# Replacing the three per-layer evacuation semaphores with one running counter, and dropping the scalar engine's wait on the pooled reductions

A Trainium2 kernel in raw Bass, reviewed for correctness before it was run.

## The reference

~~~python
import numpy as np
import jax
import jax.numpy as jnp
def _softmax(x, axis=-1):
    return jax.nn.softmax(x, axis=axis)
def _gelu(x):
    return jax.nn.gelu(x, approximate=True)
def _silu(x):
    return jax.nn.silu(x)
def _sigmoid(x):
    return jax.nn.sigmoid(x)
def _layernorm(x, axis=-1, eps=1e-05):
    m = jnp.mean(x, axis=axis, keepdims=True)
    v = jnp.var(x, axis=axis, keepdims=True)
    return (x - m) / jnp.sqrt(v + eps)
def _scatter_add(tgt, idx, src, axis=0):
    return tgt.at[idx].add(src)
def _segment_sum(src, seg, n):
    return jax.ops.segment_sum(src, seg, n)
kernel_name = 'mk_dlrm_tower_d1_rec_r8_613f3c'
def setup_inputs(seed: int=0):
    np.random.seed(seed)
    _w = jnp.asarray
    def _rec_inputs():
        import jax
        import jax.numpy as jnp
        _tk = jax.random.key(seed)
        dense_ctx = jax.random.normal(jax.random.fold_in(_tk, 190), (2048, 16), jnp.float32)
        ids = jnp.stack([jax.random.randint(jax.random.fold_in(_tk, 200 + f), (2048,), 0, v, jnp.int32) for f, v in enumerate([12500, 125000, 1250, 1250, 1000, 1250, 1250, 1000, 12500, 1250, 1250, 1000, 12500, 1000, 1250, 12500, 12500, 125000, 1000, 12500, 1000, 1250, 1000, 125000, 12500, 12500, 1000, 1000, 1250, 1000, 125000, 1000])], axis=1)
        tbl_0 = 0.05 * jax.random.normal(jax.random.fold_in(_tk, 500 + 0), (12500, 16), jnp.float32)
        tbl_1 = 0.05 * jax.random.normal(jax.random.fold_in(_tk, 500 + 1), (125000, 16), jnp.float32)
        tbl_2 = 0.05 * jax.random.normal(jax.random.fold_in(_tk, 500 + 2), (1250, 16), jnp.float32)
        tbl_3 = 0.05 * jax.random.normal(jax.random.fold_in(_tk, 500 + 3), (1250, 16), jnp.float32)
        tbl_4 = 0.05 * jax.random.normal(jax.random.fold_in(_tk, 500 + 4), (1000, 16), jnp.float32)
        tbl_5 = 0.05 * jax.random.normal(jax.random.fold_in(_tk, 500 + 5), (1250, 16), jnp.float32)
        tbl_6 = 0.05 * jax.random.normal(jax.random.fold_in(_tk, 500 + 6), (1250, 16), jnp.float32)
        tbl_7 = 0.05 * jax.random.normal(jax.random.fold_in(_tk, 500 + 7), (1000, 16), jnp.float32)
        tbl_8 = 0.05 * jax.random.normal(jax.random.fold_in(_tk, 500 + 8), (12500, 16), jnp.float32)
        tbl_9 = 0.05 * jax.random.normal(jax.random.fold_in(_tk, 500 + 9), (1250, 16), jnp.float32)
        tbl_10 = 0.05 * jax.random.normal(jax.random.fold_in(_tk, 500 + 10), (1250, 16), jnp.float32)
        tbl_11 = 0.05 * jax.random.normal(jax.random.fold_in(_tk, 500 + 11), (1000, 16), jnp.float32)
        tbl_12 = 0.05 * jax.random.normal(jax.random.fold_in(_tk, 500 + 12), (12500, 16), jnp.float32)
        tbl_13 = 0.05 * jax.random.normal(jax.random.fold_in(_tk, 500 + 13), (1000, 16), jnp.float32)
        tbl_14 = 0.05 * jax.random.normal(jax.random.fold_in(_tk, 500 + 14), (1250, 16), jnp.float32)
        tbl_15 = 0.05 * jax.random.normal(jax.random.fold_in(_tk, 500 + 15), (12500, 16), jnp.float32)
        tbl_16 = 0.05 * jax.random.normal(jax.random.fold_in(_tk, 500 + 16), (12500, 16), jnp.float32)
        tbl_17 = 0.05 * jax.random.normal(jax.random.fold_in(_tk, 500 + 17), (125000, 16), jnp.float32)
        tbl_18 = 0.05 * jax.random.normal(jax.random.fold_in(_tk, 500 + 18), (1000, 16), jnp.float32)
        tbl_19 = 0.05 * jax.random.normal(jax.random.fold_in(_tk, 500 + 19), (12500, 16), jnp.float32)
        tbl_20 = 0.05 * jax.random.normal(jax.random.fold_in(_tk, 500 + 20), (1000, 16), jnp.float32)
        tbl_21 = 0.05 * jax.random.normal(jax.random.fold_in(_tk, 500 + 21), (1250, 16), jnp.float32)
        tbl_22 = 0.05 * jax.random.normal(jax.random.fold_in(_tk, 500 + 22), (1000, 16), jnp.float32)
        tbl_23 = 0.05 * jax.random.normal(jax.random.fold_in(_tk, 500 + 23), (125000, 16), jnp.float32)
        tbl_24 = 0.05 * jax.random.normal(jax.random.fold_in(_tk, 500 + 24), (12500, 16), jnp.float32)
        tbl_25 = 0.05 * jax.random.normal(jax.random.fold_in(_tk, 500 + 25), (12500, 16), jnp.float32)
        tbl_26 = 0.05 * jax.random.normal(jax.random.fold_in(_tk, 500 + 26), (1000, 16), jnp.float32)
        tbl_27 = 0.05 * jax.random.normal(jax.random.fold_in(_tk, 500 + 27), (1000, 16), jnp.float32)
        tbl_28 = 0.05 * jax.random.normal(jax.random.fold_in(_tk, 500 + 28), (1250, 16), jnp.float32)
        tbl_29 = 0.05 * jax.random.normal(jax.random.fold_in(_tk, 500 + 29), (1000, 16), jnp.float32)
        tbl_30 = 0.05 * jax.random.normal(jax.random.fold_in(_tk, 500 + 30), (125000, 16), jnp.float32)
        tbl_31 = 0.05 * jax.random.normal(jax.random.fold_in(_tk, 500 + 31), (1000, 16), jnp.float32)
        _rk = jax.random.fold_in(_tk, 7)
        W_top1 = 0.0693375 * jax.random.normal(jax.random.fold_in(_tk, 801), (208, 512), jnp.float32)
        W_top2 = 0.0441942 * jax.random.normal(jax.random.fold_in(_tk, 802), (512, 256), jnp.float32)
        W_top3 = 0.0625 * jax.random.normal(jax.random.fold_in(_tk, 803), (256, 1), jnp.float32)
        b_top1 = jnp.zeros((512,), jnp.float32)
        b_top2 = jnp.zeros((256,), jnp.float32)
        return (dense_ctx, ids, tbl_0, tbl_1, tbl_2, tbl_3, tbl_4, tbl_5, tbl_6, tbl_7, tbl_8, tbl_9, tbl_10, tbl_11, tbl_12, tbl_13, tbl_14, tbl_15, tbl_16, tbl_17, tbl_18, tbl_19, tbl_20, tbl_21, tbl_22, tbl_23, tbl_24, tbl_25, tbl_26, tbl_27, tbl_28, tbl_29, tbl_30, tbl_31, W_top1, b_top1, W_top2, b_top2, W_top3)
    dense_ctx, ids, tbl_0, tbl_1, tbl_2, tbl_3, tbl_4, tbl_5, tbl_6, tbl_7, tbl_8, tbl_9, tbl_10, tbl_11, tbl_12, tbl_13, tbl_14, tbl_15, tbl_16, tbl_17, tbl_18, tbl_19, tbl_20, tbl_21, tbl_22, tbl_23, tbl_24, tbl_25, tbl_26, tbl_27, tbl_28, tbl_29, tbl_30, tbl_31, W_top1, b_top1, W_top2, b_top2, W_top3 = _rec_inputs()
    def _L0_rec_setup():
        import jax, jax.numpy as jnp
        import numpy as np
        B, M, D = (2048, 32, 16)
        LAYERS = [64, 64, 64]
        key = jax.random.key(seed)
        ks = jax.random.split(key, 4)
        inp = {'embeddings': jax.random.normal(ks[0], (B, M, D), dtype=jnp.float32)}
        hk_1 = M
        for i, hk in enumerate(LAYERS):
            scale = (2.0 / (M * hk_1 + hk)) ** 0.5
            inp[f'W{i}'] = jax.random.normal(ks[i + 1], (M, hk_1, hk), dtype=jnp.float32) * scale
            hk_1 = hk
        return inp
    _L0_rec_all = _L0_rec_setup()
    _L0_rec_in = {k: v for k, v in _L0_rec_all.items() if k in ('W0', 'W1', 'W2')}
    del _L0_rec_all
    return {'dense_ctx': dense_ctx, 'ids': ids, 'tbl_0': tbl_0, 'tbl_1': tbl_1, 'tbl_2': tbl_2, 'tbl_3': tbl_3, 'tbl_4': tbl_4, 'tbl_5': tbl_5, 'tbl_6': tbl_6, 'tbl_7': tbl_7, 'tbl_8': tbl_8, 'tbl_9': tbl_9, 'tbl_10': tbl_10, 'tbl_11': tbl_11, 'tbl_12': tbl_12, 'tbl_13': tbl_13, 'tbl_14': tbl_14, 'tbl_15': tbl_15, 'tbl_16': tbl_16, 'tbl_17': tbl_17, 'tbl_18': tbl_18, 'tbl_19': tbl_19, 'tbl_20': tbl_20, 'tbl_21': tbl_21, 'tbl_22': tbl_22, 'tbl_23': tbl_23, 'tbl_24': tbl_24, 'tbl_25': tbl_25, 'tbl_26': tbl_26, 'tbl_27': tbl_27, 'tbl_28': tbl_28, 'tbl_29': tbl_29, 'tbl_30': tbl_30, 'tbl_31': tbl_31, 'W_top1': W_top1, 'b_top1': b_top1, 'W_top2': W_top2, 'b_top2': b_top2, 'W_top3': W_top3, 'L0_rec_W0': _L0_rec_in['W0'], 'L0_rec_W1': _L0_rec_in['W1'], 'L0_rec_W2': _L0_rec_in['W2']}
def reference(dense_ctx, ids, tbl_0, tbl_1, tbl_2, tbl_3, tbl_4, tbl_5, tbl_6, tbl_7, tbl_8, tbl_9, tbl_10, tbl_11, tbl_12, tbl_13, tbl_14, tbl_15, tbl_16, tbl_17, tbl_18, tbl_19, tbl_20, tbl_21, tbl_22, tbl_23, tbl_24, tbl_25, tbl_26, tbl_27, tbl_28, tbl_29, tbl_30, tbl_31, W_top1, b_top1, W_top2, b_top2, W_top3, L0_rec_W0, L0_rec_W1, L0_rec_W2):
    import jax
    import jax.numpy as jnp
    def _L0_rec_ref(embeddings, W0, W1, W2):
        import jax, jax.numpy as jnp
        import numpy as np
        B, M, D = (2048, 32, 16)
        LAYERS = [64, 64, 64]
        x0 = embeddings
        xk = x0
        outs = []
        for W in (W0, W1, W2):
            xk = jax.nn.relu(jnp.einsum('bmd,bhd,mhk->bkd', x0, xk, W))
            outs.append(jnp.sum(xk, axis=2))
        return jnp.concatenate(outs, axis=1)
    e = jnp.stack([tbl_0[ids[:, 0]], tbl_1[ids[:, 1]], tbl_2[ids[:, 2]], tbl_3[ids[:, 3]], tbl_4[ids[:, 4]], tbl_5[ids[:, 5]], tbl_6[ids[:, 6]], tbl_7[ids[:, 7]], tbl_8[ids[:, 8]], tbl_9[ids[:, 9]], tbl_10[ids[:, 10]], tbl_11[ids[:, 11]], tbl_12[ids[:, 12]], tbl_13[ids[:, 13]], tbl_14[ids[:, 14]], tbl_15[ids[:, 15]], tbl_16[ids[:, 16]], tbl_17[ids[:, 17]], tbl_18[ids[:, 18]], tbl_19[ids[:, 19]], tbl_20[ids[:, 20]], tbl_21[ids[:, 21]], tbl_22[ids[:, 22]], tbl_23[ids[:, 23]], tbl_24[ids[:, 24]], tbl_25[ids[:, 25]], tbl_26[ids[:, 26]], tbl_27[ids[:, 27]], tbl_28[ids[:, 28]], tbl_29[ids[:, 29]], tbl_30[ids[:, 30]], tbl_31[ids[:, 31]]], axis=1)
    z = _L0_rec_ref(e, L0_rec_W0, L0_rec_W1, L0_rec_W2)
    z = z.reshape(z.shape[0], -1)
    h = jnp.concatenate([z, dense_ctx], axis=1)
    h = jnp.maximum(h @ W_top1 + b_top1, 0.0)
    h = jnp.maximum(h @ W_top2 + b_top2, 0.0)
    y = h @ W_top3
    return y
_drawn_inputs = setup_inputs
def setup_inputs(seed=0):
    import zlib
    import numpy as np
    out = dict(_drawn_inputs(seed))
    spreads = {'b_top1': (0.0, 2.0), 'b_top2': (0.0, 0.8)}
    factors = {'tbl_0': 8.0,
     'tbl_1': 8.0,
     'tbl_2': 8.0,
     'tbl_3': 8.0,
     'tbl_4': 8.0,
     'tbl_5': 8.0,
     'tbl_6': 8.0,
     'tbl_7': 8.0,
     'tbl_8': 8.0,
     'tbl_9': 8.0,
     'tbl_10': 8.0,
     'tbl_11': 8.0,
     'tbl_12': 8.0,
     'tbl_13': 8.0,
     'tbl_14': 8.0,
     'tbl_15': 8.0,
     'tbl_16': 8.0,
     'tbl_17': 8.0,
     'tbl_18': 8.0,
     'tbl_19': 8.0,
     'tbl_20': 8.0,
     'tbl_21': 8.0,
     'tbl_22': 8.0,
     'tbl_23': 8.0,
     'tbl_24': 8.0,
     'tbl_25': 8.0,
     'tbl_26': 8.0,
     'tbl_27': 8.0,
     'tbl_28': 8.0,
     'tbl_29': 8.0,
     'tbl_30': 8.0,
     'tbl_31': 8.0,
     'L0_rec_W0': 3.589,
     'L0_rec_W1': 8.0,
     'L0_rec_W2': 8.0,
     'dense_ctx': 7.431}
    for name, (base, spread) in spreads.items():
        noise = np.random.default_rng([zlib.crc32(name.encode()), seed]).standard_normal(out[name].shape)
        drawn = base * np.exp(spread * noise) if base else spread * noise
        out[name] = jnp.asarray(drawn.astype(out[name].dtype))
    for name, factor in factors.items():
        out[name] = (out[name] * factor).astype(out[name].dtype)
    return out
~~~

## The kernel before

This version passed the check below.

~~~python
import concourse.bass as bass
from concourse import mybir
from contextlib import ExitStack
BATCH, FIELDS, DIM, HID = 2048, 32, 16, 64
P = 128
BLOCK = P
BLOCKS = BATCH // BLOCK
BANK = 512
GROUP_D = BANK // BLOCK
GROUPS = DIM // GROUP_D
STEP = 2 * BANK
STEPS_PER_BLOCK = GROUPS // 2
COLS = DIM * BLOCK
FIELD_GROUP = P // DIM
FIELD_GROUPS = FIELDS // FIELD_GROUP
SCRATCH_DMAS = 2
DUP = 2 * FIELDS
DELTAS = [(1, 2), (2, 4), (9, 2), (0, 4), (16, 4)]
SYMMETRIC = 3
T0 = len(DELTAS)
T1 = FIELDS // 2
LOAD = 4
LOADS = T1 // LOAD
assert LOAD == 4
POOL_EVERY = 4
POOL_TILES = [j for j in range(T1) if j % POOL_EVERY == POOL_EVERY - 1]
DVE_TILES = [j for j in range(T1) if j % POOL_EVERY != POOL_EVERY - 1]
NV, NP = len(DVE_TILES), len(POOL_TILES)
RING_V, RING_0, RING_P = 6, 2, NP
EARLY = 20
LATE = FIELDS - EARLY
TOP1, TOP2 = 512, 256
Z_COLS = 3 * HID
CHUNK = BANK
def odd_tiles(j):
    return (j + 1) // 2
def build(nc, dense_t, ids, tables, w0a, w0b, w1, w2, w_top1, b_top1, w_top2, b_top2, w_top3, out):
    F32, I32 = mybir.dt.float32, mybir.dt.int32
    ALU, ACT, AX = mybir.AluOpType, mybir.ActivationFunctionType, mybir.AxisListType
    scratch = nc.dram_tensor("x0_rows", (BLOCKS, DUP, COLS), F32, kind="Internal")
    def x0_rows(block, row, column, pattern):
        return bass.AP(scratch, block * (DUP * COLS) + (row * COLS + column), pattern)
    ctx = ExitStack()
    with ctx:
        def sb(name, shape, dt=F32):
            return ctx.enter_context(nc.sbuf_tensor(name, shape, dt))
        def pb(name, shape, dt=F32):
            return ctx.enter_context(nc.psum_tensor(name, shape, dt))
        def sem(name):
            return ctx.enter_context(nc.semaphore(name))
        ident = sb("ident", [P, P])
        fold = sb("fold", [P, HID])
        w0 = sb("w0", [P, T0, HID])
        w0_mirror = sb("w0_mirror", [P, SYMMETRIC, HID])
        wk = [sb("w1_sb", [P, T1, HID]), sb("w2_sb", [P, T1, HID])]
        wt1 = sb("wt1", [P, 2, TOP1])
        wt2 = sb("wt2", [P, TOP1 // P, TOP2])
        wt3 = sb("wt3", [P, TOP2 // P, 1])
        bt1 = sb("bt1", [P, TOP1 // P])
        bt2 = sb("bt2", [P, TOP2 // P])
        idx_first = sb("idx_first", [P, FIELDS], I32)
        idx_early = sb("idx_early", [P, EARLY], I32)
        idx_late = sb("idx_late", [P, LATE], I32)
        emb = sb("emb", [P, FIELDS, DIM])
        x0t = sb("x0t", [P, FIELD_GROUPS, BLOCK])
        x0_quad = sb("x0_quad", [P, STEP])
        x0_rot = sb("x0_rot", [P, T0, STEP])
        spread = sb("spread", [P, T1, STEP])
        xs = [sb("x1_sb", [P, STEP]), sb("x2_sb", [P, STEP])]
        z0 = sb("z0", [P, RING_0, STEP])
        zv = sb("zv", [P, RING_V, STEP])
        zp = sb("zp", [P, RING_P, STEP])
        act_out = [sb(f"act_out{n}", [P, STEPS_PER_BLOCK * GROUP_D, BLOCK]) for n in range(3)]
        pooled = sb("pooled", [P, 3, BATCH])
        top_z = spread[:, 0:1, :].rearrange("p a (t n) -> p (a t) n", t=2)
        top_h1 = spread[:, 1:3, :].rearrange("p a (t n) -> p (a t) n", t=2)
        top_h2 = spread[:, 3:4, :].rearrange("p a (t n) -> p (a t) n", t=2)
        top_y = spread[0:1, 4:6, :].rearrange("p a n -> p (a n)")
        dense = spread[:, 6:8, :].rearrange("p a n -> p (a n)")
        acc = [pb("acc0", [P, BANK]), pb("acc1", [P, BANK])]
        xp = [pb("x1_ps", [P, STEP]), pb("x2_ps", [P, STEP])]
        pt = pb("pt", [P, FIELD_GROUPS, BLOCK])
        top_ps = pb("top_ps", [P, BANK])
        w_in = sem("w_in")
        idx_first_in, idx_early_in, idx_late_in = sem("idx_first_in"), sem("idx_early_in"), sem("idx_late_in")
        first_gathered, early_gathered, late_gathered = sem("first_gathered"), sem("early_gathered"), sem("late_gathered")
        scratch_written = sem("scratch_written")
        quad_in = sem("quad_in")
        rot_in = [sem(f"rot_in{t}") for t in range(T0)]
        full_in = [sem(f"full_in{g}") for g in range(LOADS)]
        half_in = [sem(f"half_in{g}") for g in range(LOADS)]
        dense_in = sem("dense_in")
        out_written = sem("out_written")
        ident_ready, fold_ready, w0_ready = sem("ident_ready"), sem("fold_ready"), sem("w0_ready")
        transposed, x0t_ready = sem("transposed"), sem("x0t_ready")
        spread_ready = sem("spread_ready")
        z0_ready, zv_ready, zp_ready = sem("z0_ready"), sem("zv_ready"), sem("zp_ready")
        z0_used, zv_used, zp_used = sem("z0_used"), sem("zv_used"), sem("zp_used")
        xp_ready = [sem("x1_ps_ready"), sem("x2_ps_ready")]
        xs_ready = [sem("x1_sb_ready"), sem("x2_sb_ready")]
        act_ready = [sem(f"act_ready{n}") for n in range(3)]
        pooled_ready = [sem(f"pooled_ready{n}") for n in range(3)]
        fold_done, top_z_ready = sem("fold_done"), sem("top_z_ready")
        h1_done, h1_ready = sem("h1_done"), sem("h1_ready")
        h2_done, h2_ready = sem("h2_done"), sem("h2_ready")
        y_done, y_ready = sem("y_done"), sem("y_ready")
        LAST = BLOCKS - 1
        block = ctx.enter_context(nc.Block())
        @block.sync
        def _(sp):
            def load_operands0(b, h, step):
                sp.wait_ge(z0_ready, step * T0)
                sp.dma_start(x0_quad[:, :], x0_rows(b, 0, h * STEP, [[COLS, FIELDS], [0, 4], [1, STEP]])
                             ).then_inc(quad_in, 16)
                for t, (first, by) in enumerate(DELTAS):
                    sp.dma_start(x0_rot[:, t, :],
                                 x0_rows(b, first, h * STEP, [[COLS, FIELDS], [by * COLS, 4], [1, STEP]])
                                 ).then_inc(rot_in[t], 16)
            def load_spread(b, h, g):
                for odd in range(2):
                    rows = HID // 2 if odd else HID
                    for field in range(2):
                        j = LOAD * g + odd
                        sp.dma_start(spread[HID * field:HID * field + rows, j:j + LOAD - 1:2, :],
                                     x0_rows(b, 2 * j + field, h * STEP,
                                             [[0, rows], [4 * COLS, LOAD // 2], [1, STEP]])
                                     ).then_inc((half_in if odd else full_in)[g], 16)
            def write_scratch(b):
                for half in range(2):
                    sp.dma_start(x0_rows(b, half * FIELDS, 0, [[BLOCK, P], [FIELD_GROUP * COLS, FIELD_GROUPS], [1, BLOCK]]),
                                 x0t[:, :, :]).then_inc(scratch_written, 16)
            ids_b = ids.rearrange("(n p) f -> n p f", p=BLOCK)
            sp.dma_start(idx_first[:, :], ids_b[0, :, :]).then_inc(idx_first_in, 16)
            sp.dma_start(idx_early[:, :], ids_b[1, :, 0:EARLY]).then_inc(idx_early_in, 16)
            sp.dma_start(idx_late[:, :], ids_b[1, :, EARLY:FIELDS]).then_inc(idx_late_in, 16)
            for dst, src in ((w0[:, :, :], w0a), (w0_mirror[:, :, :], w0b), (wk[0][:, :, :], w1),
                             (wk[1][:, :, :], w2), (wt1[:, 0, :], w_top1[0:P, :]),
                             (wt1[0:Z_COLS + DIM - P, 1, :], w_top1[P:Z_COLS + DIM, :]),
                             (wt2[:, :, :], w_top2.rearrange("(t p) n -> p t n", p=P)),
                             (wt3[:, 0, :], w_top3[0:P, :]), (wt3[:, 1, :], w_top3[P:2 * P, :]),
                             (bt1[:, :], b_top1), (bt2[:, :], b_top2)):
                sp.dma_start(dst, src).then_inc(w_in, 16)
            sp.wait_ge(x0t_ready, 1)
            write_scratch(0)
            sp.wait_ge(scratch_written, 16 * SCRATCH_DMAS)
            load_operands0(0, 0, 0)
            for g in range(LOADS):
                load_spread(0, 0, g)
            load_operands0(0, 1, 1)
            def half(i, h, last=False, more=True):
                s = 2 * i + h
                nb, nh = (i, 1) if h == 0 else (i + 1, 0)
                if h == 1 and not last:
                    load_operands0(i + 1, 1, 2 * i + 3)
                if not (last and h == 1):
                    for g in range(LOADS):
                        sp.wait_ge(zp_used, NP * (2 * s + 1) + (g + 1))
                        load_spread(nb, nh, g)
                        if h == 0 and g == 0 and more:
                            sp.wait_ge(early_gathered, 16 * EARLY * (i + 1))
                            sp.dma_start(idx_early[:, :], ids_b[i + 2, :, 0:EARLY]).then_inc(idx_early_in, 16)
                if h == 0 and not last:
                    sp.wait_ge(x0t_ready, i + 2)
                    write_scratch(i + 1)
                    if more:
                        sp.wait_ge(late_gathered, 16 * LATE * (i + 1))
                        sp.dma_start(idx_late[:, :], ids_b[i + 2, :, EARLY:FIELDS]).then_inc(idx_late_in, 16)
                    sp.wait_ge(scratch_written, 16 * SCRATCH_DMAS * (i + 2))
                    load_operands0(i + 1, 0, 2 * i + 2)
            with sp.Fori(0, LAST - 1) as i:
                half(i, 0)
                half(i, 1)
            half(LAST - 1, 0, more=False)
            half(LAST - 1, 1, more=False)
            half(LAST, 0, last=True, more=False)
            sp.wait_ge(zp_used, NP * 4 * BLOCKS)
            sp.dma_start(dense[Z_COLS - P:Z_COLS - P + DIM, :], dense_t).then_inc(dense_in, 16)
            for c in range(BATCH // CHUNK):
                sp.wait_ge(y_ready, c + 1)
                sp.dma_start(out[:, c * CHUNK:(c + 1) * CHUNK], top_y[:, c * CHUNK:(c + 1) * CHUNK]
                             ).then_inc(out_written, 16)
            sp.wait_ge(out_written, 16 * (BATCH // CHUNK))
        @block.gpsimd
        def _(pool):
            def gather(f, idx, gathered):
                nc.gpsimd.indirect_dma_start(emb[:, f, :], None, tables[f],
                                             bass.IndirectOffsetOnAxis(ap=idx, axis=0)).then_inc(gathered, 16)
            def early(f):
                gather(f, idx_early[:, f:f + 1], early_gathered)
            def late(f):
                gather(EARLY + f, idx_late[:, f:f + 1], late_gathered)
            def product(layer, run, k):
                nc.gpsimd.tensor_tensor(out=zp[:, k, :], in0=spread[:, POOL_TILES[k], :], in1=xs[layer - 1][:, :],
                                        op=ALU.mult).then_inc(zp_ready, 1)
            nc.gpsimd.memset(ident[:, :], 0.0).then_inc(ident_ready, 1)
            nc.gpsimd.memset(fold[:, :], 0.0).then_inc(fold_ready, 1)
            pool.wait_ge(ident_ready, 1)
            nc.gpsimd.affine_select(out=ident[:, :], in_=ident[:, :], compare_op=ALU.not_equal, fill=1.0, base=0,
                                    pattern=[[-1, P]], channel_multiplier=1).then_inc(ident_ready, 1)
            pool.wait_ge(idx_first_in, 16)
            for f in range(FIELDS):
                gather(f, idx_first[:, f:f + 1], first_gathered)
            for n, base in enumerate((0, -HID)):
                pool.wait_ge(fold_ready, n + 1)
                nc.gpsimd.affine_select(out=fold[:, :], in_=fold[:, :], compare_op=ALU.not_equal, fill=1.0, base=base,
                                        pattern=[[-1, HID]], channel_multiplier=1).then_inc(fold_ready, 1)
            pool.wait_ge(idx_early_in, 16)
            pool.wait_ge(idx_late_in, 16)
            pool.wait_ge(transposed, 1)
            for f in range(EARLY - NP):
                early(f)
            pool.wait_ge(xs_ready[0], 1)
            for k in range(NP):
                pool.wait_ge(spread_ready, odd_tiles(POOL_TILES[k]))
                product(1, 0, k)
                early(EARLY - NP + k)
            def half(i, h, last=False, more=True):
                s = 2 * i + h
                if h == 0 and not last:
                    for f in range(LATE - NP):
                        late(f)
                if h == 1 and more:
                    for f in range(NP, EARLY - 2 * NP):
                        early(f)
                for k in range(NP):
                    if h == 0 and not last:
                        late(LATE - NP + k)
                    if h == 1 and more:
                        early(EARLY - 2 * NP + k)
                    if k == 0:
                        pool.wait_ge(xs_ready[1], s + 1)
                    pool.wait_ge(zp_used, NP * (2 * s) + k + 1)
                    product(2, 2 * s + 1, k)
                if last and h == 1:
                    return
                pool.wait_ge(xs_ready[0], s + 2)
                for k in range(NP):
                    pool.wait_ge(zp_used, NP * (2 * s + 1) + k + 1)
                    if h == 0 and more and k == 1:
                        pool.wait_ge(transposed, i + 2)
                        pool.wait_ge(idx_early_in, 16 * (i + 2))
                    if h == 1 and more and k == NP - 1:
                        pool.wait_ge(idx_late_in, 16 * (i + 2))
                    pool.wait_ge(spread_ready, T1 // 2 * (s + 1) + odd_tiles(POOL_TILES[k]))
                    product(1, 2 * s + 2, k)
                    if h == 0 and more and k > 0:
                        if k == 1:
                            early(0)
                        early(k)
                    if h == 1 and more:
                        early(EARLY - NP + k)
            with pool.Fori(0, LAST - 1) as i:
                half(i, 0)
                half(i, 1)
            half(LAST - 1, 0, more=False)
            half(LAST - 1, 1, more=False)
            half(LAST, 0, last=True, more=False)
            half(LAST, 1, last=True, more=False)
        @block.vector
        def _(dve):
            dve.wait_ge(w_in, 16 * 11)
            nc.vector.tensor_tensor(out=w0[:, 0:SYMMETRIC, :], in0=w0[:, 0:SYMMETRIC, :], in1=w0_mirror[:, :, :],
                                    op=ALU.add).then_inc(w0_ready, 1)
            def layer0(step, parity):
                dve.wait_ge(quad_in, 16 * (step + 1))
                for t in range(T0):
                    dve.wait_ge(rot_in[t], 16 * (step + 1))
                    if not (isinstance(step, int) and step * T0 + t < RING_0):
                        dve.wait_ge(z0_used, step * T0 + (t + 1 - RING_0))
                    nc.vector.tensor_tensor(out=z0[:, (parity * T0 + t) % RING_0, :], in0=x0_quad[:, :],
                                            in1=x0_rot[:, t, :], op=ALU.mult).then_inc(z0_ready, 1)
            def layer(number, step, run):
                dve.wait_ge(xp_ready[number - 1], step + 1)
                for k, j in enumerate(DVE_TILES):
                    if not (isinstance(run, int) and run * NV + k < RING_V):
                        dve.wait_ge(zv_used, run * NV + (k + 1 - RING_V))
                    if number == 1 and j % 2:
                        dve.wait_ge(spread_ready, step * (T1 // 2) + odd_tiles(j))
                    elif number == 1:
                        dve.wait_ge(full_in[j // LOAD], 32 * (step + 1))
                    nc.vector.tensor_tensor(out=zv[:, k % RING_V, :], in0=xp[number - 1][:, :], in1=spread[:, j, :],
                                            op=ALU.mult).then_inc(zv_ready, 1)
            def pool_dims(n, i):
                dve.wait_ge(act_ready[n], 2 * i + 2)
                nc.vector.tensor_reduce(out=pooled[:, n, bass.ds(i * BLOCK, BLOCK)],
                                        in_=act_out[n][:, :, :].rearrange("p d b -> p b d"),
                                        axis=AX.X, op=ALU.add).then_inc(pooled_ready[n], 1)
            layer0(0, 0)
            layer(1, 0, 0)
            def body(i, last=False):
                layer0(2 * i + 1, 1)
                layer(2, 2 * i, 4 * i + 1)
                layer(1, 2 * i + 1, 4 * i + 2)
                pool_dims(0, i)
                if not last:
                    layer0(2 * i + 2, 0)
                layer(2, 2 * i + 1, 4 * i + 3)
                pool_dims(1, i)
                if not last:
                    layer(1, 2 * i + 2, 4 * i + 4)
                pool_dims(2, i)
            with dve.Fori(0, LAST) as i:
                body(i)
            body(LAST, last=True)
        @block.scalar
        def _(act):
            def copy_x0t(b):
                act.wait_ge(transposed, b + 1)
                if not (isinstance(b, int) and b == 0):
                    act.wait_ge(scratch_written, 16 * SCRATCH_DMAS * b)
                nc.scalar.activation(x0t[:, :, :], pt[:, :, :], ACT.Copy).then_inc(x0t_ready, 1)
            def spread_halves(step, g):
                act.wait_ge(half_in[g], 32 * (step + 1))
                for j in range(LOAD * g + 1, LOAD * g + LOAD, 2):
                    for q in (0, HID):
                        ins = nc.scalar.activation(spread[q + 32:q + 64, j, :], spread[q:q + 32, j, :], ACT.Copy)
                    ins.then_inc(spread_ready, 1)
            def evacuate(n, step, bank, consumed, count, i, h):
                act.wait_ge(consumed, count)
                if n < 2:
                    for operand, ready in ((xp[n], xp_ready[n]), (xs[n], xs_ready[n])):
                        for ab in range(2):
                            for dst in (0, HID):
                                ins = nc.scalar.activation(operand[dst:dst + HID, ab * BANK:(ab + 1) * BANK],
                                                           acc[bank][HID * ab:HID * ab + HID, :], ACT.Relu)
                        ins.then_inc(ready, 1)
                act.wait_ge(pooled_ready[n], i)
                nc.scalar.activation(act_out[n][:, h * GROUP_D:(h + 1) * GROUP_D, :],
                                     acc[bank][:, :].rearrange("p (d b) -> p d b", d=GROUP_D),
                                     ACT.Relu).then_inc(act_ready[n], 1)
            copy_x0t(0)
            spread_halves(0, 0)
            evacuate(0, 0, 0, z0_used, T0, 0, 0)
            for g in range(1, LOADS):
                spread_halves(0, g)
            def half(i, h, last=False):
                s = 2 * i + h
                end = last and h == 1
                evacuate(1, s, (1 + 3 * h) % 2, zp_used, NP * (2 * s + 1), i, h)
                if not end:
                    evacuate(0, s + 1, (2 + 3 * h) % 2, z0_used, T0 * (s + 2), i + h, 1 - h)
                    for g in range(LOADS - 1):
                        spread_halves(s + 1, g)
                    if h == 0 and not last:
                        copy_x0t(i + 1)
                evacuate(2, s, (3 + 3 * h) % 2, zp_used, NP * (2 * s + 2), i, h)
                if not end:
                    spread_halves(s + 1, LOADS - 1)
            with act.Fori(0, LAST) as i:
                half(i, 0)
                half(i, 1)
            half(LAST, 0, last=True)
            half(LAST, 1, last=True)
            act.wait_ge(zp_used, NP * 4 * BLOCKS)
            act.wait_ge(dense_in, 16)
            for c in range(BATCH // CHUNK):
                cs = slice(c * CHUNK, (c + 1) * CHUNK)
                rows = Z_COLS - P
                act.wait_ge(fold_done, c + 1)
                if c > 0:
                    act.wait_ge(h1_done, c * (TOP1 // P))
                nc.scalar.activation(top_z[:, 0, :], acc[0][:, :], ACT.Copy)
                nc.scalar.activation(top_z[0:rows, 1, :], acc[1][0:rows, :], ACT.Copy)
                nc.scalar.activation(top_z[rows:rows + DIM, 1, :], dense[rows:rows + DIM, cs], ACT.Copy
                                     ).then_inc(top_z_ready, 1)
                for t in range(TOP1 // P):
                    act.wait_ge(h1_done, c * (TOP1 // P) + t + 1)
                    if c > 0 and t == 0:
                        act.wait_ge(h2_done, c * (TOP2 // P))
                    nc.scalar.activation(top_h1[:, t, :], xp[t // 2][:, (t % 2) * BANK:(t % 2 + 1) * BANK],
                                         ACT.Relu, bias=bt1[:, t:t + 1]).then_inc(h1_ready, 1)
                for t in range(TOP2 // P):
                    act.wait_ge(h2_done, c * (TOP2 // P) + t + 1)
                    if c > 0 and t == 0:
                        act.wait_ge(y_done, c)
                    nc.scalar.activation(top_h2[:, t, :], [top_ps, pt][t][:, :] if t == 0 else
                                         pt[:, :, :].rearrange("p g b -> p (g b)"),
                                         ACT.Relu, bias=bt2[:, t:t + 1]).then_inc(h2_ready, 1)
                act.wait_ge(y_done, c + 1)
                nc.scalar.activation(top_y[0:1, cs], top_ps[0:1, :], ACT.Copy).then_inc(y_ready, 1)
        @block.tensor
        def _(pe):
            def transpose_block(b):
                by_group = emb[:, :, :].rearrange("p (g m) d -> p g (m d)", g=FIELD_GROUPS)
                if not (isinstance(b, int) and b == 0):
                    pe.wait_ge(early_gathered, 16 * EARLY * b)
                    pe.wait_ge(late_gathered, 16 * LATE * b)
                    pe.wait_ge(x0t_ready, b)
                for g in range(FIELD_GROUPS):
                    ins = nc.tensor.transpose(pt[:, g, :], by_group[:, g, :], ident[:, :])
                ins.then_inc(transposed, 1)
            def contract(bank, weights, z, first, last, used):
                for ab in range(2):
                    ins = nc.tensor.matmul(acc[bank][64 * ab:64 * ab + 64, :], weights,
                                           z[:, ab * BANK:(ab + 1) * BANK], start=first, stop=last)
                ins.then_inc(used, 1)
            def layer0(step, parity, bank):
                for t in range(T0):
                    pe.wait_ge(z0_ready, step * T0 + (t + 1))
                    contract(bank, w0[:, t, :], z0[:, (parity * T0 + t) % RING_0, :], t == 0, t == T0 - 1, z0_used)
            def layer(number, run, bank, between=None):
                k_v = k_p = 0
                for j in range(T1):
                    if j in POOL_TILES:
                        pe.wait_ge(zp_ready, run * NP + (k_p + 1))
                        contract(bank, wk[number - 1][:, j, :], zp[:, k_p, :], j == 0, j == T1 - 1, zp_used)
                        k_p += 1
                    else:
                        pe.wait_ge(zv_ready, run * NV + (k_v + 1))
                        contract(bank, wk[number - 1][:, j, :], zv[:, k_v % RING_V, :], j == 0, j == T1 - 1, zv_used)
                        k_v += 1
                    if j == 1 and between is not None:
                        transpose_block(between)
            pe.wait_ge(ident_ready, 2)
            pe.wait_ge(first_gathered, 16 * FIELDS)
            transpose_block(0)
            pe.wait_ge(w0_ready, 1)
            layer0(0, 0, 0)
            layer(1, 0, 1)
            def half(i, h, last=False):
                s = 2 * i + h
                end = last and h == 1
                if not end:
                    pe.wait_ge(act_ready[2], s)
                    layer0(s + 1, 1 - h, (2 + 3 * h) % 2)
                pe.wait_ge(act_ready[1], s + 1)
                layer(2, 2 * s + 1, (3 + 3 * h) % 2)
                if not end:
                    pe.wait_ge(act_ready[0], s + 2)
                    layer(1, 2 * s + 2, (4 + 3 * h) % 2, i + 1 if h == 0 and not last else None)
            with pe.Fori(0, LAST) as i:
                half(i, 0)
                half(i, 1)
            half(LAST, 0, last=True)
            half(LAST, 1, last=True)
            pe.wait_ge(act_ready[2], 2 * BLOCKS)
            pe.wait_ge(fold_ready, 3)
            for n in range(3):
                pe.wait_ge(pooled_ready[n], BLOCKS)
            rows = Z_COLS + DIM - P
            for c in range(BATCH // CHUNK):
                cs = slice(c * CHUNK, (c + 1) * CHUNK)
                if c > 0:
                    pe.wait_ge(top_z_ready, c)
                nc.tensor.matmul(acc[0][0:HID, :], fold[:, :], pooled[:, 0, cs], start=True, stop=True)
                nc.tensor.matmul(acc[0][HID:P, :], fold[:, :], pooled[:, 1, cs], start=True, stop=True)
                nc.tensor.matmul(acc[1][0:HID, :], fold[:, :], pooled[:, 2, cs], start=True, stop=True
                                 ).then_inc(fold_done, 1)
                pe.wait_ge(top_z_ready, c + 1)
                for t in range(TOP1 // P):
                    if c > 0:
                        pe.wait_ge(h1_ready, (c - 1) * (TOP1 // P) + t + 1)
                    dst = xp[t // 2][:, (t % 2) * BANK:(t % 2 + 1) * BANK]
                    nc.tensor.matmul(dst, wt1[:, 0, t * P:(t + 1) * P], top_z[:, 0, :], start=True, stop=False)
                    nc.tensor.matmul(dst, wt1[0:rows, 1, t * P:(t + 1) * P], top_z[0:rows, 1, :],
                                     start=False, stop=True).then_inc(h1_done, 1)
                if c > 0:
                    pe.wait_ge(y_ready, c)
                for u in range(TOP2 // P):
                    dst = top_ps[:, :] if u == 0 else pt[:, :, :].rearrange("p g b -> p (g b)")
                    for t in range(TOP1 // P):
                        if u == 0:
                            pe.wait_ge(h1_ready, c * (TOP1 // P) + t + 1)
                        ins = nc.tensor.matmul(dst, wt2[:, t, u * P:(u + 1) * P], top_h1[:, t, :],
                                               start=(t == 0), stop=(t == TOP1 // P - 1))
                    ins.then_inc(h2_done, 1)
                for u in range(TOP2 // P):
                    pe.wait_ge(h2_ready, c * (TOP2 // P) + u + 1)
                    ins = nc.tensor.matmul(top_ps[0:1, :], wt3[:, u, :], top_h2[:, u, :],
                                           start=(u == 0), stop=(u == TOP2 // P - 1))
                ins.then_inc(y_done, 1)
def kernel(**inputs):
    import numpy as np
    import concourse.bacc as bacc
    from concourse.bass_utils import run_bass_kernel_spmd
    def plain(name):
        return np.ascontiguousarray(inputs[name])
    W0 = plain("L0_rec_W0")
    m = np.arange(FIELDS)[:, None, None]
    delta = np.array([[first + by * i for first, by in DELTAS] for i in range(4)])[None, :, :]
    other = (m + delta) % FIELDS
    arrays = {"dense_t": np.ascontiguousarray(plain("dense_ctx").T), "ids": plain("ids")}
    for f in range(FIELDS):
        arrays[f"tbl_{f}"] = plain(f"tbl_{f}")
    arrays["w0a"] = np.ascontiguousarray(W0[m, other].reshape(P, T0, HID))
    arrays["w0b"] = np.ascontiguousarray(W0[other, m][:, :, :SYMMETRIC].reshape(P, SYMMETRIC, HID))
    for n in (1, 2):
        w = plain(f"L0_rec_W{n}").reshape(T1, P, HID)
        arrays[f"w{n}"] = np.ascontiguousarray(w.transpose(1, 0, 2))
    arrays["w_top1"] = plain("W_top1")
    arrays["b_top1"] = np.ascontiguousarray(plain("b_top1").reshape(TOP1 // P, P).T)
    arrays["w_top2"] = plain("W_top2")
    arrays["b_top2"] = np.ascontiguousarray(plain("b_top2").reshape(TOP2 // P, P).T)
    arrays["w_top3"] = plain("W_top3")
    nc = bacc.Bacc("TRN2", target_bir_lowering=False, num_devices=1)
    aps = {name: nc.dram_tensor(name, a.shape, mybir.dt.from_np(a.dtype), kind="ExternalInput").ap()
           for name, a in arrays.items()}
    out = nc.dram_tensor("out", (1, BATCH), mybir.dt.float32, kind="ExternalOutput").ap()
    build(nc, aps["dense_t"], aps["ids"], [aps[f"tbl_{f}"] for f in range(FIELDS)], aps["w0a"], aps["w0b"],
          aps["w1"], aps["w2"], aps["w_top1"], aps["b_top1"], aps["w_top2"], aps["b_top2"], aps["w_top3"], out)
    r = run_bass_kernel_spmd(nc, [arrays], core_ids=[0])
    return r.results[0]["out"].reshape(BATCH, 1)
~~~

## The change

The scalar engine evacuates the three layers' accumulators in one fixed program order, so a single counter `evacuated` can stand for all three `act_ready` semaphores, with each consumer waiting for the position of the evacuation it needs. The wait on `pooled_ready[n]` before rewriting `act_out[n]` is removed. The accumulator that `evacuate` waits for was built from vector products issued after the previous reduction of that buffer, so the order already holds. The result is fewer semaphores and fewer waits on the scalar engine's path.

~~~diff
--- before.py
+++ after.py
@@ -97,9 +97,9 @@
         z0_ready, zv_ready, zp_ready = sem("z0_ready"), sem("zv_ready"), sem("zp_ready")
         z0_used, zv_used, zp_used = sem("z0_used"), sem("zv_used"), sem("zp_used")
         xp_ready = [sem("x1_ps_ready"), sem("x2_ps_ready")]
         xs_ready = [sem("x1_sb_ready"), sem("x2_sb_ready")]
-        act_ready = [sem(f"act_ready{n}") for n in range(3)]
+        evacuated = sem("evacuated")
         pooled_ready = [sem(f"pooled_ready{n}") for n in range(3)]
         fold_done, top_z_ready = sem("fold_done"), sem("top_z_ready")
         h1_done, h1_ready = sem("h1_done"), sem("h1_ready")
         h2_done, h2_ready = sem("h2_done"), sem("h2_ready")
@@ -280,9 +280,9 @@
                         dve.wait_ge(full_in[j // LOAD], 32 * (step + 1))
                     nc.vector.tensor_tensor(out=zv[:, k % RING_V, :], in0=xp[number - 1][:, :], in1=spread[:, j, :],
                                             op=ALU.mult).then_inc(zv_ready, 1)
             def pool_dims(n, i):
-                dve.wait_ge(act_ready[n], 2 * i + 2)
+                dve.wait_ge(evacuated, 6 * i + (3, 5, 7)[n])
                 nc.vector.tensor_reduce(out=pooled[:, n, bass.ds(i * BLOCK, BLOCK)],
                                         in_=act_out[n][:, :, :].rearrange("p d b -> p b d"),
                                         axis=AX.X, op=ALU.add).then_inc(pooled_ready[n], 1)
             layer0(0, 0)
@@ -314,37 +314,36 @@
                 for j in range(LOAD * g + 1, LOAD * g + LOAD, 2):
                     for q in (0, HID):
                         ins = nc.scalar.activation(spread[q + 32:q + 64, j, :], spread[q:q + 32, j, :], ACT.Copy)
                     ins.then_inc(spread_ready, 1)
-            def evacuate(n, step, bank, consumed, count, i, h):
+            def evacuate(n, bank, consumed, count, h):
                 act.wait_ge(consumed, count)
                 if n < 2:
                     for operand, ready in ((xp[n], xp_ready[n]), (xs[n], xs_ready[n])):
                         for ab in range(2):
                             for dst in (0, HID):
                                 ins = nc.scalar.activation(operand[dst:dst + HID, ab * BANK:(ab + 1) * BANK],
                                                            acc[bank][HID * ab:HID * ab + HID, :], ACT.Relu)
                         ins.then_inc(ready, 1)
-                act.wait_ge(pooled_ready[n], i)
                 nc.scalar.activation(act_out[n][:, h * GROUP_D:(h + 1) * GROUP_D, :],
                                      acc[bank][:, :].rearrange("p (d b) -> p d b", d=GROUP_D),
-                                     ACT.Relu).then_inc(act_ready[n], 1)
+                                     ACT.Relu).then_inc(evacuated, 1)
             copy_x0t(0)
             spread_halves(0, 0)
-            evacuate(0, 0, 0, z0_used, T0, 0, 0)
+            evacuate(0, 0, z0_used, T0, 0)
             for g in range(1, LOADS):
                 spread_halves(0, g)
             def half(i, h, last=False):
                 s = 2 * i + h
                 end = last and h == 1
-                evacuate(1, s, (1 + 3 * h) % 2, zp_used, NP * (2 * s + 1), i, h)
+                evacuate(1, (1 + 3 * h) % 2, zp_used, NP * (2 * s + 1), h)
                 if not end:
-                    evacuate(0, s + 1, (2 + 3 * h) % 2, z0_used, T0 * (s + 2), i + h, 1 - h)
+                    evacuate(0, (2 + 3 * h) % 2, z0_used, T0 * (s + 2), 1 - h)
                     for g in range(LOADS - 1):
                         spread_halves(s + 1, g)
                     if h == 0 and not last:
                         copy_x0t(i + 1)
-                evacuate(2, s, (3 + 3 * h) % 2, zp_used, NP * (2 * s + 2), i, h)
+                evacuate(2, (3 + 3 * h) % 2, zp_used, NP * (2 * s + 2), h)
                 if not end:
                     spread_halves(s + 1, LOADS - 1)
             with act.Fori(0, LAST) as i:
                 half(i, 0)
@@ -420,21 +419,21 @@
             def half(i, h, last=False):
                 s = 2 * i + h
                 end = last and h == 1
                 if not end:
-                    pe.wait_ge(act_ready[2], s)
+                    pe.wait_ge(evacuated, 3 * s + 1)
                     layer0(s + 1, 1 - h, (2 + 3 * h) % 2)
-                pe.wait_ge(act_ready[1], s + 1)
+                pe.wait_ge(evacuated, 3 * s + 2)
                 layer(2, 2 * s + 1, (3 + 3 * h) % 2)
                 if not end:
-                    pe.wait_ge(act_ready[0], s + 2)
+                    pe.wait_ge(evacuated, 3 * s + 3)
                     layer(1, 2 * s + 2, (4 + 3 * h) % 2, i + 1 if h == 0 and not last else None)
             with pe.Fori(0, LAST) as i:
                 half(i, 0)
                 half(i, 1)
             half(LAST, 0, last=True)
             half(LAST, 1, last=True)
-            pe.wait_ge(act_ready[2], 2 * BLOCKS)
+            pe.wait_ge(evacuated, 6 * BLOCKS)
             pe.wait_ge(fold_ready, 3)
             for n in range(3):
                 pe.wait_ge(pooled_ready[n], BLOCKS)
             rows = Z_COLS + DIM - P
~~~

## The check

The check is the build for the chip, then a run in the instruction-level simulator with its race detector on. The run must end, and the outputs must be finite and agree with the reference within bounds. The ways it can end:

A. it passes
B. a data race: two accesses to the same memory (SBUF, PSUM or DRAM) that nothing orders, a PSUM bank conflict among them
C. a semaphore race: a wait that different increments can meet, or an increment or clear that is not ordered with a wait and can change what the wait sees
D. deadlock or hang: instructions wait on each other for ever, whether the build finds the cycle, the simulator stops, or the run times out
E. NaN or inf turns up in an output or on the way
F. wrong values: finite, but they differ from the reference by more than the check allows
G. a read of memory that was never written or still holds another tile's data, or an access out of bounds
H. the build refuses the kernel: no space, an operand or instruction that the hardware rules do not allow, or a check of the builder such as low-precision accumulation
I. the chip stops the program with an error

## The review, before the run

**What the counter means.** Write E(n,s) for the evacuation of layer n at step s. The scalar engine issues E(0,0) first. Each `half` then issues E(1,s), E(0,s+1), E(2,s), except that the last half skips E(0,s+1) under `if not end:`. The counter after each is therefore:
- E(0,0) = 1
- E(1,s) = 3s+2
- E(0,s+1) = 3s+3
- E(2,s) = 3s+4 for s ≤ 30
- at s = 31 there is no E(0,32), so E(1,31) = 95 and E(2,31) = 96

Total increments: 1 before the loop, 15 trips × 6 = 90, then 3 in `half(LAST, 0, last=True)` and 2 in `half(LAST, 1, last=True)`. That is 96.

**Tensor engine waits.**
- `pe.wait_ge(evacuated, 3 * s + 1)` is E(2,s-1), the old `act_ready[2] >= s`. At s = 0 it asks for E(0,0), which depends only on `layer0(0, 0, 0)`, already issued. Safe.
- `3 * s + 2` is E(1,s), and 95 at s = 31 is reached. Safe.
- `3 * s + 3` is E(0,s+1), used only when `not end`. Safe.
- `pe.wait_ge(evacuated, 6 * BLOCKS)` is 96, exactly the total. Safe.

**Vector engine waits.** `dve.wait_ge(evacuated, 6 * i + (3, 5, 7)[n])` must cover E(n,2i+1).
- n = 0: 3(2i)+3 = 6i+3. Right; 93 at i = 15.
- n = 1: 3(2i+1)+2 = 6i+5. Right; 95 at i = 15.
- n = 2: 3(2i+1)+4 = 6i+7. Right for i = 0 to 14 (97 - 6 = 91 at i = 14).
- n = 2 at i = 15: `body(LAST, last=True)` calls `pool_dims(2, i)` with i = 15, so the wait is for 97. The counter stops at 96, because the final half has no E(0,32). The formula counts an evacuation that `if not end:` skips.

Nothing else increments `evacuated`. The vector engine therefore stops before its last `tensor_reduce`, and `pooled_ready[2]` stays at 15. The tensor engine passes `evacuated >= 96` but stops at `pe.wait_ge(pooled_ready[n], BLOCKS)` for n = 2. The scalar engine waits on `fold_done`, and the sync engine waits on `y_ready`. No engine can release the others.

**The removed `pooled_ready` wait on `act_out`.** The write of E(n,2i+2) must follow the vector engine's read in `pool_dims(n, i)`.
- n = 0: `z0_used >= T0*(2i+3)` follows the tensor engine's `z0_ready` waits for `layer0(2i+2)`, which the vector engine issues after `pool_dims(0, i)`.
- n = 1: `zp_used` at run 4i+4 follows the matmul of tile 14, which waited for `zv_ready` from `layer(1, 2i+2)`, issued after `pool_dims(1, i)`.
- n = 2: run 4i+5 uses `layer(2, 2i+2)` products of the next body, issued after `pool_dims(2, i)`.
- E(n,2i+1) follows E(n,2i) on the same engine.

These chains rest on the vector engine's program order. The unchanged reuse of `xp[0]` relies on the same kind of chain, so no race is expected here.

**Accumulator banks.** The tensor engine's restarts of `acc[0]` and `acc[1]` still follow the same evacuations as before, one for one. No new bank conflict.

**Semaphore race.** `evacuated` has one producer, the scalar engine, which increments it in order. It is never cleared. Each wait has one meaning.

**Build, shapes, numerics.** No tile, operand, dtype or matmul changed. The expression `6 * i + constant` has the same form as existing loop-register waits. Values up to the stall are unchanged.

**Least trusted place.** `pool_dims(2, LAST)`: 97 awaited against 96 delivered.

Chances: A 2%, B 2%, C 1%, D 93%, E 0.5%, F 0.5%, G 0.5%, H 0.4%, I 0.1%.

Forecast: D

## The result

The version deadlocked.

~~~text
DeadlockException: Deadlock detected!
simulate(): machine quiescent with 51 timeline(s) still parked — deadlock:
  core 0 I-1510: parked on SemWait { wait: SyncWait { sync_type: semaphore, id: 140, ant_name: Some("evacuated"), wait_mode: sem_ge_imm, wait_value: Some(97), wait_reg: None }, receive_overhead_ns: 7 }
  core 0 I-1738: parked on SemWait { wait: SyncWait { sync_type: semaphore, id: 144, ant_name: Some("fold_done"), wait_mode: sem_ge_imm, wait_value: Some(1), wait_reg: None }, receive_overhead_ns: 8 }
  core 0 I-1739: parked on DeviceAcquire { device: Engine { engine: Activation, component: WAIT_STAGE }, role: OTHER, parts: DeviceParts { mask: 65535, mode: 0 } }
  core 0 I-1740: parked on DeviceAcquire { device: Engine { engine: Activation, component: WAIT_STAGE }, role: OTHER, parts: DeviceParts { mask: 65535, mode: 0 } }
  core 0 I-1742: parked on DeviceAcquire { device: Engine { engine: Activation, component: WAIT_STAGE }, role: OTHER, parts: DeviceParts { mask: 65535, mode: 0 } }
  core 0 I-1744: parked on DeviceAcquire { device: Engine { engine: Activation, component: WAIT_STAGE }, role: OTHER, parts: DeviceParts { mask: 65535, mode: 0 } }
  core 0 I-1746: parked on DeviceAcquire { device: Engine { engine: Activation, component: WAIT_STAGE }, role: OTHER, parts: DeviceParts { mask: 65535, mode: 0 } }
  core 0 I-1748: parked on DeviceAcquire { device: Engine { engine: Activation, component: WAIT_STAGE }, role: OTHER, parts: DeviceParts { mask: 65535, mode: 0 } }
  core 0 I-1750: parked on DeviceAcquire { device: Engine { engine: Activation, component: WAIT_STAGE }, role: OTHER, parts: DeviceParts { mask: 65535, mode: 0 } }
  core 0 I-1752: parked on DeviceAcquire { device: Engine { engine: Activation, component: WAIT_STAGE }, role: OTHER, parts: DeviceParts { mask: 65535, mode: 0 } }
  core 0 I-2508: parked on DeviceAcquire { device: Engine { engine: PE, component: WAIT_STAGE }, role: OTHER, parts: DeviceParts { mask: 65535, mode: 0 } }
  core 0 I-2508: parked on SemWait { wait: SyncWait { sync_type: semaphore, id: 143, ant_name: Some("pooled_ready2"), wait_mode: sem_ge_imm, wait_value: Some(16), wait_reg: None }, receive_overhead_ns: 29 }
  core 0 I-2509: parked on DeviceAcquire { device: Engine { engine: PE, component: WAIT_STAGE }, role: OTHER, parts: DeviceParts { mask: 65535, mode: 0 } }
  core 0 I-2510: parked on DeviceAcquire { device: Engine { engine: PE, component: WAIT_STAGE }, role: OTHER, parts: DeviceParts { mask: 65535, mode: 0 } }
[cut]
~~~

## The repair

A later version passed the same check. Against the failing version:

~~~diff
--- before.py
+++ after.py
@@ -280,8 +280,8 @@
                         dve.wait_ge(full_in[j // LOAD], 32 * (step + 1))
                     nc.vector.tensor_tensor(out=zv[:, k % RING_V, :], in0=xp[number - 1][:, :], in1=spread[:, j, :],
                                             op=ALU.mult).then_inc(zv_ready, 1)
-            def pool_dims(n, i):
-                dve.wait_ge(evacuated, 6 * i + (3, 5, 7)[n])
+            def pool_dims(n, i, runs=None):
+                dve.wait_ge(evacuated, runs or 6 * i + (3, 5, 7)[n])
                 nc.vector.tensor_reduce(out=pooled[:, n, bass.ds(i * BLOCK, BLOCK)],
                                         in_=act_out[n][:, :, :].rearrange("p d b -> p b d"),
                                         axis=AX.X, op=ALU.add).then_inc(pooled_ready[n], 1)
@@ -298,7 +298,7 @@
                 pool_dims(1, i)
                 if not last:
                     layer(1, 2 * i + 2, 4 * i + 4)
-                pool_dims(2, i)
+                pool_dims(2, i, 6 * BLOCKS if last else None)
             with dve.Fori(0, LAST) as i:
                 body(i)
             body(LAST, last=True)
~~~

## Which parts matter

Each of these was run through the same check:

- only the part of the repair at lines 283 to 284 (from `def pool_dims(n, i):`) of the failing version: deadlocked, as before

## Why

**The fault.** `pool_dims` now waits with `dve.wait_ge(evacuated, 6 * i + (3, 5, 7)[n])`. For n = 2 the constant 7 assumes that `evacuate(0, ...)` for the following step comes before `evacuate(2, ...)` in the scalar engine's order. In the last half that evacuation does not exist, because `if not end:` skips it.

**The count.** The scalar engine increments `evacuated` as follows:
- once before its loop;
- six times in each of 15 trips, which brings the counter to 91;
- three times in `half(LAST, 0, last=True)`, to 94;
- twice in `half(LAST, 1, last=True)`, for layers 1 and 2, to 95 and 96.

The last reduction of layer 2 asks for 6·15 + 7 = 97. The waits for layers 0 and 1 at i = 15 ask for 93 and 95, and both are reached. Inside the loop, layer 2's largest wait is 6·14 + 7 = 91, which is also reached. The wait it replaced, `dve.wait_ge(act_ready[n], 2 * i + 2)`, counted each layer by itself, so a skipped evacuation of layer 0 could not shift layer 2's target.

**How the message comes about.** `pool_dims(2, i)` in `body(LAST, last=True)` is the last statement of the vector program. The scalar engine's last increment of `evacuated` stands before its tail, which begins with the waits for `zp_used` and `dense_in` and reaches `act.wait_ge(fold_done, c + 1)`. The tensor engine's wait for `pooled_ready[n]` stands before the first matmul that leads to `fold_done`.

The dump shows all three:
- I-1510 waits for `evacuated` with `wait_value: Some(97)`. The value is an immediate, and no other wait on that counter asks for 97.
- I-2508 waits for `pooled_ready2` at 16, which only the blocked reduction can complete.
- I-1738 waits for `fold_done` at 1, so the scalar engine is past every evacuation, and no later line of it increments `evacuated`.

The root is not a circle. The vector engine waits for an increment that no instruction performs, the tensor engine waits for the vector engine, and the scalar engine waits for the tensor engine.

**The repair.** `pool_dims` gains `runs=None` and waits for `runs or 6 * i + (3, 5, 7)[n]`. The call becomes `pool_dims(2, i, 6 * BLOCKS if last else None)`, so the final wait is 96.

This is a cure. The 94th and 96th increments are layer 2's evacuations for steps 30 and 31, so at 96 both halves of `act_out[2]` have been written before the reduction reads them.

The run of parts agrees. The new signature and wait alone deadlocked as before, since with `runs` left at `None` the target is still 97. The changed call is what lowers it, but it needs the new parameter. The call alone was not run; by the code it would pass a third argument to a function of two.

**What has nothing to do with it.** The repair keeps the removal of `act.wait_ge(pooled_ready[n], i)`, and the repaired version passed with the race detector on. The tensor engine's new waits, `6 * BLOCKS` among them, are also unchanged in it.

**Not settled.** The dump is cut, so the sync engine's place is not shown. By the code it would be at `y_ready`.

## On a chip

A chip would hang too: the code never makes the 97th increment, so the wait can never be met. The Trainium skill, in Debugging Trainium Hangs, names an unsatisfiable set of semaphore waits among the usual causes of a kernel hang; no chip run is shown.

## The review in hindsight

The review was right in both letter and place. The deciding step was to total the increments trip by trip, "That is 96", and then to put i = 15 into each of the three wait formulas instead of stopping at the general case. That gave "the wait is for 97. The counter stops at 96, because the final half has no E(0,32)", and the dump prints the awaited 97.

It also predicted the tensor engine's stop at `pooled_ready` for n = 2 and the scalar engine's at `fold_done`, both of which appear. Its finding that removing the `pooled_ready` wait left the order intact is supported by the repaired version, which keeps the removal and passes. The run shows no real flaw in it. By the code, one remark is too narrow: E(0,0) does not depend "only on `layer0(0, 0, 0)`", since `copy_x0t(0)` and `spread_halves(0, 0)` stand before it on the scalar engine; the wait is met all the same.

## What to carry to other kernels

When several semaphores are merged into one running counter, each wait value depends on every event of that counter that comes before the awaited one. Recount the waits on the peeled first and last trips, where a guard such as `if not end:` drops events that the loop formula still counts. Compare the largest value any wait asks for with the total number of increments; here 97 against 96 was enough to show the hang. The corrected value must still cover the last write that the reader needs.
